# Two-layer block: recurrence with routed experts, then attention with gated experts

A Trainium2 kernel in raw Bass, and a series of changes to it. Each change is traced through the code, then its result is given.

The first layer pushes `N` = 48 groups of four slot tiles through a pipeline: SyncE loads rows, TensorE transposes and multiplies, ScalarE copies and activates, and VectorE forms the hidden products while it normalises sequence pairs for the second layer between groups. The second layer loops over 16 sequences, with scores, exponentials and values beside a top-2 expert network whose gates are prepared in the batches of `BATCHES`. Pairs that the expert loop does not normalise are normalised inside this second loop, at the iterations that `NORM_AT` names; their mix and, but for the first sum of pair 3, their expert sums run there in the iterations just before. PSUM banks and single SBUF buffers such as `mg`, `mth`, `pr` and `f_sb` are reused from iteration to iteration. All order between engines comes from counting semaphores, and `Chain` marks order dependent instructions on one engine.

## The inputs

The reference program's inputs, by name, type and shape:

~~~text
L0_attn_x: float32 [16, 256, 128]
L0_attn_phazor: float32 [128, 2]
L0_attn_phazor_init: float32 [128, 2]
L0_attn_last_conv_re: float32 [128]
L0_attn_last_conv_im: float32 [128]
L0_ffn_router_w: float32 [128, 32]
L0_ffn_w_gate: float32 [32, 128, 96]
L0_ffn_w_up: float32 [32, 128, 96]
L0_ffn_w_down: float32 [32, 96, 128]
L0_ffn_sh_gate: float32 [128, 256]
L0_ffn_sh_up: float32 [128, 256]
L0_ffn_sh_down: float32 [256, 128]
L0_ffn_sh_gate_w: float32 [128, 1]
L1_attn_wq: float32 [128, 128]
L1_attn_bq: float32 [128]
L1_attn_wk: float32 [128, 128]
L1_attn_bk: float32 [128]
L1_attn_wv: float32 [128, 128]
L1_attn_bv: float32 [128]
L1_ffn_w_gate: float32 [8, 128]
L1_ffn_w_fc: float32 [8, 64, 128]
L1_ffn_w_proj: float32 [8, 128, 64]
~~~

## The kernel

This version passes the check below. Parts that the changes do not touch are left out, as marked.

~~~python
from contextlib import ExitStack
import concourse.bass as bass
from concourse import mybir
ALU = mybir.AluOpType
ACT = mybir.ActivationFunctionType
AX = mybir.AxisListType
F32 = mybir.dt.float32
BF16 = mybir.dt.bfloat16
I32 = mybir.dt.int32
U32 = mybir.dt.uint32
P = 128
SEQ = 256
NSEQ = 16
NT = NSEQ * SEQ // P
GT = 4
NG = NT // GT
GW = GT * P
E0, I0, TOP0 = 32, 96, 4
ISH = 256
E1, I1 = 8, 64
CH1 = E1 * I1 // P
NH = 2
HT = NT // NH
ST = -(-(HT * P * TOP0 + E0 * (P - 1)) // P // GT) * GT
SG = ST // GT
FSEQ = NSEQ // 2
VW = P + 1
NORM_AT = {2: 3, 4: 4, 6: 5, 8: 6, 10: 7}
BATCHES = ((0, 2), (2, 1), (3, 1), (4, 1), (5, 1), (6, 1), (7, 1))
BT = 8
EARLY = 2
EPS = 1e-5
FIRST = 2
SCALE = float(P) ** -0.5
class Chain:
    def __init__(self, eng, sem):
        self.eng, self.sem, self.n, self.base = eng, sem, 0, 0
    def mark(self, ins):
        self.n += 1
        ins.then_inc(self.sem, 1)
        return self.base + self.n
    def after(self, mark):
        self.eng.wait_ge(self.sem, mark)
    def link(self, ins):
        self.after(self.mark(ins))
    def link_beside(self, step, count):
        done = [0]
        def link(ins):
            m = self.mark(ins)
            if done[0] < count:
                step(done[0])
                done[0] += 1
            self.after(m)
        return link
def turned(b):
    return NORM_AT.get(b)
def summed(b):
    for ahead in (2, 1):
        if b > 0 and turned(b + ahead) is not None:
            return 2 * turned(b + ahead) + 2 - ahead
    return None
def gated(b):
    if b in (-1, 0):
        return b + 1
    for k, (first, count) in enumerate(BATCHES[2:], 2):
        if turned(b - 2) == first + count - 1:
            return k
    return None
def batch_of(b):
    for k, (first, count) in enumerate(BATCHES):
        if first <= b // 2 < first + count:
            return k, b - 2 * first
def rsqrt_steps(nc, link, y, v, h):
    w = y.shape[-1]
# ... lines 75 to 82 left out
def build(nc, x, phazor, phazor_init, last_re, last_im, router_w, w_gate, w_up, w_down, sh_gate, sh_up,
          sh_down, sh_gate_w, wq, bq, wk, bk, wv, bv, w_gate1, w_fc, w_proj, out):
    slot_rows = [nc.dram_tensor(f"slot_rows{r}", [ST * P, P], F32, kind="Internal").ap() for r in range(NH)]
    expert_rows = [nc.dram_tensor(f"expert_rows{r}", [ST * P, P], F32, kind="Internal").ap() for r in range(NH)]
# ... lines 87 to 91 left out
    with ctx:
        def sb(name, shape, dt=F32):
            return ctx.enter_context(nc.sbuf_tensor(name, shape, dt))
        def sem(name):
            return ctx.enter_context(nc.semaphore(name))
# ... lines 97 to 211 left out
        ps = ctx.enter_context(nc.psum_tensor("ps", [P, 8, 512], F32))
        def bank(n, width=512):
            return ps[:, n, 0:width]
        x_in = [sem(f"x_in{g}") for g in range(NG)]
# ... lines 216 to 278 left out
        d_vs = sem("d_vs")
        d_hg = sem("d_hg")
        d_gd = sem("d_gd")
        d_gth = sem("d_gth")
# ... lines 283 to 287 left out
        d_s = sem("d_s")
        d_nmx = sem("d_nmx")
        biases = sem("biases")
        parts_zero = sem("parts_zero")
        d_p = sem("d_p")
        d_pT = sem("d_pT")
        d_pTs = sem("d_pTs")
        d_o = sem("d_o")
        d_os = sem("d_os")
        d_rden = sem("d_rden")
        d_moe = sem("d_moe")
        d_mth = sem("d_mth")
        d_fin = sem("d_fin")
        stored = [sem(f"stored{u}") for u in range(2)]
        N_W = 12
        N_FILL = 6
        RANKS_AFTER, IDS_AFTER = 2, 6
        N = NH * SG
        def half_starts(n):
            return n % SG == 0
        def half_ends(n):
            return n % SG == SG - 1
        def turned_s(n):
            b = EARLY - 1 + n // 2
            return b if n and n % 2 == 0 and b < NSEQ else None
        def norm_step(n):
            since = n - (NH * SG + 1 - 5 * FSEQ // 2)
            return (since // 5, since % 5) if since >= 0 else (0, -1)
        def down_bank(n):
            return 0 if n == N - 1 else 6
        block = ctx.enter_context(nc.Block())
        @block.sync
        def _(sp):
            for t, (a, b, src) in enumerate(((0, 2, phazor), (2, 4, phazor_init),
                                             (4, 5, last_re.rearrange("(d a) -> d a", a=1)),
                                             (5, 6, last_im.rearrange("(d a) -> d a", a=1)))):
# ... lines 324 to 351 left out
            for r in range(NH):
# ... lines 353 to 356 left out
                if r == 0:
                    sp.dma_start(w_gu[:, :, 0:I0], w_gate.rearrange("e h i -> h e i")).then_inc(we_in, 16)
                    sp.dma_start(w_gu[:, :, I0:2 * I0], w_up.rearrange("e h i -> h e i")).then_inc(we_in, 16)
                    sp.dma_start(w_dn[:].rearrange("i (e h) -> i e h", e=E0),
                                 w_down.rearrange("e i h -> i e h")).then_inc(we_in, 16)
            def store(r, it, slot):
                sp.wait_ge(e_out, r * SG + it + 1)
                sp.dma_start(expert_groups[r][bass.ds(it, 1), :, :].rearrange("a p n -> (a p) n"),
                             eo[slot]).then_inc(e_stored[slot], 16)
            def load(r, it, slot):
                if not (isinstance(it, int) and it < 4 and r == 0):
                    sp.wait_ge(e_xT, r * SG + it - 4 + 1)
                sp.dma_start(rows[slot], slot_groups[r][bass.ds(it, 1), :, :]
                             .rearrange("a p n -> (a p) n")).then_inc(rows_in[slot], 16)
            LAG = 7
            for r in range(NH):
                if r:
                    for it in range(SG - LAG, SG - 2):
                        store(r - 1, it, it % 4)
                sp.wait_ge(sent[r], 16 * HT * TOP0)
                for it in range(8):
                    if r and it in (2, 3):
                        store(r - 1, SG - 4 + it, it)
                    load(r, it, it % 4)
                    if it >= LAG:
                        store(r, it - LAG, (it - LAG) % 4)
                with sp.Fori(2, SG // 4) as i:
                    for s in range(4):
                        load(r, i * 4 + s, s)
                        store(r, i * 4 + s - LAG, (s - LAG) % 4)
            def store_out(b, u):
                sp.wait_ge(d_fin, b + 1)
                sp.dma_start(out_rows[bass.ds(b, 1), :, :, :].rearrange("a p t d -> (a p) t d"),
                             fin[u]).then_inc(stored[u], 16)
            for it in range(SG - LAG, SG):
                store(NH - 1, it, it % 4)
            with sp.Fori(0, NSEQ // 2 - 1) as i:
                for u in range(2):
# ... lines 395 to 400 left out
        def _(pool):
# ... lines 402 to 422 left out
            def scaled(dst, table, by):
                return g.tensor_scalar(dst, table, by, None, ALU.mult)
            def cmul(re, im, ar, ai, br, bi, t0, t1):
                scaled(re, ar, br)
                scaled(im, ai, br)
                scaled(t0, ai, bi)
                chain.link(scaled(t1, ar, bi))
                g.tensor_tensor(re, re, t0, ALU.subtract)
                return g.tensor_tensor(im, im, t1, ALU.add)
# ... lines 432 to 457 left out
            for b in range(NSEQ):
                r = b // (NSEQ // NH)
                if b % (NSEQ // NH) == 0:
                    for u in range(4):
                        pool.wait_ge(e_stored[u], 16 * (r + 1) * SG // 4)
                if b >= 4:
                    pool.wait_ge(c_f, b - 3)
# ... lines 465 to 470 left out
        def _(pe):
# ... lines 472 to 496 left out
            def tile_ids(r):
                pe.wait_ge(ex_ready, r + 1)
                pe.transpose(ps[0:1, 7, 0:ST], tile_ex[0:ST, :], ident[0:ST, 0:ST]).then_inc(exT_row, 1)
# ... lines 500 to 531 left out
            pe.wait_ge(wT_sb, 4)
            def shared_in(it, u, first=False):
                if not first:
                    pe.wait_ge(sh_hid, it - 1)
# ... lines 536 to 552 left out
            def turn_s(b):
                pe.wait_ge(recurred, b + 1)
                if not (isinstance(b, int) and b == 0):
                    pe.wait_ge(s_tok, b)
                for j in range(2):
                    mm = pe.transpose(ps[:, 7, j * P:(j + 1) * P], s_rec[:, j * P:(j + 1) * P], ident[:])
                mm.then_inc(s_ps, 1)
            HS = NSEQ // NH
# ... lines 561 to 583 left out
            def ids(at):
                _, v = nc.values_load_multi_w_load_instructions(
                    tile_expert[0:1, bass.ds(at, GT)], engines=[mybir.EngineType.PE], min_val=0, max_val=E0 - 1,
                    skip_runtime_bounds_check_because="VectorE clamps the ids to E0 - 1")
                return v
            def rows_T(n, slot, fills, first=False):
                pe.wait_ge(rows_in[slot], fills * 16)
                if not first:
                    pe.wait_ge(e_xTs, n)
                for j in range(GT):
                    mm = pe.transpose(ps[:, 0, j * P:(j + 1) * P], rows[slot][:, j * P:(j + 1) * P], ident[:])
                mm.then_inc(e_xT, 1)
            def act_T(n, u, first=False):
                pe.wait_ge(e_act, n + 1)
                if not first:
                    pe.wait_ge(e_aTs, n)
                for j in range(GT):
                    mm = pe.transpose(ps[0:I0, 5, j * P:(j + 1) * P], act[u][:, j, :], ident[:])
                mm.then_inc(e_aT, 1)
            def down(n, u, e, first=False):
                pe.wait_ge(e_aTs, n + 1)
                if not first and n < N - 1:
                    pe.wait_ge(e_out, n)
                for j in range(GT):
                    mm = pe.matmul(ps[:, down_bank(n), j * P:(j + 1) * P], actT[u][:, j * P:(j + 1) * P],
                                   w_dn[:, bass.ds(e[j] * P, P)], start=True, stop=True)
                mm.then_inc(e_dn, 1)
            def gate_up(n, u, e, first=False):
                pe.wait_ge(e_xTs, n + 1)
                if not first:
                    pe.wait_ge(e_act, n - 1)
                for j in range(GT):
                    mm = pe.matmul(ps[:, 1 + 2 * u + j // 2, (j % 2) * 256:(j % 2) * 256 + 2 * I0],
                                   exT[u][:, j * P:(j + 1) * P],
                                   w_gu[:, bass.ds(e[j], 1), :].rearrange("p a n -> p (a n)"),
                                   start=True, stop=True)
                mm.then_inc(e_gu, 1)
            def turn_xn(p):
                pe.wait_ge(c_xn, p + 1)
                for j in range(4):
                    mm = pe.transpose(ps[:, 7, j * P:(j + 1) * P], xn1[:, j, :], ident[:])
                mm.then_inc(c_xnT, 1)
            def gate_logits(p):
                pe.wait_ge(c_xn_kept, p + 1)
                for j in range(4):
                    mm = pe.matmul(ps[:, 7, 2 * SEQ - (4 - j) * E1:2 * SEQ - (3 - j) * E1],
                                   xn_tok[:, p * 4 + j, :], g1T[:], start=True, stop=True)
                return mm
            def turn_between(p):
                if p:
                    pe.wait_ge(c_lgs, p)
                turn_xn(p)
            def logits_between(p):
                gate_logits(p).then_inc(c_lg, 1)
            def first_products():
                pe.wait_ge(biases, 2)
                pe.wait_ge(c_lgs, FSEQ // 2 - 1)
                pe.wait_ge(e_act, N - 1)
                project(0)
                values(0)
            def start_half(n):
                rows_T(n, n % 4, n // 4 + 1, n == 0)
                rows_T(n + 1, (n + 1) % 4, (n + 1) // 4 + 1)
                gate_up(n, n % 2, ids(n * GT), n == 0)
# ... lines 648 to 661 left out
            def turned_rows(b):
                return xn_tok[:, b * 2:b * 2 + 2, :]
            def project(b):
                pe.wait_ge(c_xn_kept, b // 2 + 1)
                if b:
                    pe.wait_ge(d_nmx, b)
                pe.matmul(ps[:, 6 if b else 1, 0:SEQ], w1T[:, 0:P], turned_rows(b), start=True, stop=True).then_inc(d_qk, 1)
            def values(b):
                if b:
                    pe.wait_ge(d_vs, b)
                for j in range(2):
                    pe.matmul(ps[:, 7, j * VW:(j + 1) * VW], ones_bf[:], bv_rows[:], start=True, stop=False)
                    mm = pe.matmul(ps[:, 7, j * VW:(j + 1) * VW], turned_rows(b)[:, j, :], w1T[:, P:P + VW],
                                   start=False, stop=True)
                mm.then_inc(d_v, 1)
            for n in range(N):
                q, step = norm_step(n)
                turn = None
                if turned_s(n) is not None:
                    turn = lambda: turn_s(turned_s(n))
                if q and step == 1:
                    turn = lambda: turn_between(q - 1)
                if q and step == 2:
                    turn = lambda: logits_between(q - 1)
                if n == N - 1:
                    turn = first_products
                if half_starts(n):
                    start_half(n)
                stage_e(n, turn)
            def expert_sum(b, u, first):
                pe.wait_ge(d_hs, b + 1)
                if not first:
                    pe.wait_ge(d_fin, b)
                for j in range(2):
                    for c in range(CH1):
                        mm = pe.matmul(ps[:, 3, j * P:(j + 1) * P], hg[u][:, c, j * P:(j + 1) * P], prT[:, c, :],
                                       start=(c == 0), stop=(c == CH1 - 1))
                mm.then_inc(d_moe, 1)
            def turn_gates(k):
                pe.wait_ge(d_gate, k + 1)
                for j in range(4 * BATCHES[k][1]):
                    mm = pe.matmul(ps[:, j // 4, (j % 4) * P:(j % 4 + 1) * P],
                                   gate_parts[:, j, :, :].rearrange("p a e -> p (a e)"), ident_bf[:],
                                   start=True, stop=True)
                mm.then_inc(d_gT, 1)
            pe.wait_ge(sel_in, 32)
            pe.wait_ge(biases, 2)
            def scores(b):
                pe.wait_ge(d_qks, b + 1)
                for j in range(2):
                    mm = pe.matmul(ps[:, 6, j * SEQ:(j + 1) * SEQ], key_of[:, j * P:(j + 1) * P], turned_rows(b),
                                   start=True, stop=True)
                mm.then_inc(d_s, 1)
            def hidden_of(b):
                if b:
                    pe.wait_ge(d_hg, b)
                for c in range(CH1):
                    mm = pe.matmul(ps[:, 4 + c // 2, (c % 2) * SEQ:(c % 2 + 1) * SEQ], fcT[:, c, :], turned_rows(b),
                                   start=True, stop=True)
                mm.then_inc(d_h, 1)
            def turn_shares(b):
                pe.wait_ge(d_p, b + 1)
                if b:
                    pe.wait_ge(d_os, b)
                for k in range(2):
                    for j in range(2):
                        mm = pe.transpose(ps[:, 2, k * SEQ + j * P:k * SEQ + (j + 1) * P],
                                          pr[:, j, k * P:(k + 1) * P], ident[:])
                mm.then_inc(d_pT, 1)
            def spread_gates(b, batch, place):
                pe.wait_ge(d_gTs, batch + 1)
                for c in range(CH1):
                    mm = pe.matmul(ps[:, c // 2, (c % 2) * SEQ:(c % 2 + 1) * SEQ], expert_sel[:, c, :],
                                   gT[batch % 2][:, place * SEQ:(place + 1) * SEQ], start=True, stop=True)
                mm.then_inc(d_gb, 1)
            def output(b, u):
                pe.wait_ge(d_pTs, b + 1)
                for j in range(2):
                    for k in range(2):
                        mm = pe.matmul(ps[:, 2, j * P:(j + 1) * P], pT[:, k, j * P:(j + 1) * P],
                                       v_sb[u][:, k, 0:P], start=(k == 0), stop=(k == 1))
                mm.then_inc(d_o, 1)
            pe.wait_ge(e_out, N - 1)
            scores(0)
            pe.wait_ge(e_act, N)
            hidden_of(0)
            pe.wait_ge(e_out, N)
            for b in range(NSEQ):
                u = b % 2
                if b:
                    hidden_of(b)
                if b:
                    pe.wait_ge(d_hs, b)
                batch, place = batch_of(b)
                if b + 1 < NSEQ:
                    project(b + 1)
                if turned(b - 2) is not None:
                    gate_logits(turned(b - 2))
                if b:
                    expert_sum(b - 1, 1 - u, b == 1)
                if place == 0:
                    turn_gates(batch)
                if b + 1 < NSEQ:
                    values(b + 1)
                turn_shares(b)
                spread_gates(b, batch, place)
                if b + 1 < NSEQ:
                    scores(b + 1)
                if turned(b - 1) is not None:
                    pe.wait_ge(d_vs, b + 2)
                    turn_xn(turned(b - 1))
                output(b, u)
            expert_sum(NSEQ - 1, 1, False)
        @block.scalar
        def _(sc):
            a = nc.scalar
            chain = Chain(sc, act_link)
            sc.wait_ge(mag_ready, 1)
            sc.wait_ge(pool_c, 7)
            a.activation(cs[:, 4:5], cs[:, 3:4], ACT.Exp).then_inc(exp_ready, 1)
            a.activation(decay_t1[:], iota_t1[:], ACT.Exp, scale=cs[:, 3:4]).then_inc(exp_ready, 1)
            sc.wait_ge(exp_ready, 1)
            steps = iota_t1[:].rearrange("p (a t) -> p a t", a=1).to_broadcast([P, 2, SEQ])
            chain.link(a.activation(decay[:], steps, ACT.Identity, bias=cs[:, 4:5], scale=0.0))
            a.activation(decay[:, :, 0:1], steps[:, :, 0:1], ACT.Copy, scale=0.0).then_inc(decay_ready, 1)
            def copy_logits(it):
                sc.wait_ge(lg_ps, it + 1)
                a.copy(logits[:, it * GT:(it + 1) * GT, :].rearrange("p t e -> p (t e)"),
                       bank(2 + it % 2, GT * (E0 + 1))).then_inc(lg_sb, 1)
            def exp_top(r):
                sc.wait_ge(tw_in, r + 1)
                a.activation(tw[:], tw[:], ACT.Exp).then_inc(tw_exp, 1)
            def copy_half(r):
                for it in range(r * NG // NH, (r + 1) * NG // NH):
                    sc.wait_ge(xT_ps, it + 1)
                    a.copy(xnT[:, it * GW:(it + 1) * GW], bank(it % 2)).then_inc(xT_sb, 1)
                    if it % (NG // NH):
                        copy_logits(it - 1)
# ... lines 800 to 805 left out
            sc.wait_ge(wT_ps, 4)
            a.copy(w1T[:], bank(2, 2 * P + 2)).then_inc(wT_sb, 1)
            a.copy(fcT[:].rearrange("p a b -> p (a b)"), bank(3)).then_inc(wT_sb, 1)
            a.copy(prT[:].rearrange("p a b -> p (a b)"), bank(4)).then_inc(wT_sb, 1)
            a.copy(g1T[:], bank(5, E1))
            a.copy(bv_all, ps[0:3, 5, P:P + VW]).then_inc(wT_sb, 1)
            def stage_s(it, u):
                sc.wait_ge(sh_ps, it + 1)
                if it >= 2:
                    sc.wait_ge(sh_hid, it - 1)
                a.activation(hs_t[u][:].rearrange("p a t -> p (a t)"), bank(2 * u), ACT.Silu).then_inc(sh_silu, 1)
            def copy_s(b):
                sc.wait_ge(s_ps, b + 1)
                a.copy(xnT[:, bass.ds(b * SEQ, SEQ)], ps[:, 7, 0:SEQ]).then_inc(s_tok, 1)
# ... lines 820 to 827 left out
            def copy_xT(n, u):
                sc.wait_ge(e_xT, n + 1)
                if not (isinstance(n, int) and n < 2):
                    sc.wait_ge(e_gu, n - 1)
                a.copy(exT[u], bank(0)).then_inc(e_xTs, 1)
            def silu_gate(n, u):
                sc.wait_ge(e_gu, n + 1)
# ... lines 835 to 839 left out
            def copy_out(n, slot, rnd):
                sc.wait_ge(e_dn, n + 1)
                if not (isinstance(rnd, int) and rnd == 0):
                    sc.wait_ge(e_stored[slot], rnd * 16)
                a.copy(eo[slot], bank(down_bank(n))).then_inc(e_out, 1)
            for r in range(NH):
                sc.wait_ge(filled[r], 16 * N_FILL)
            def copy_aT(n, u):
                sc.wait_ge(e_aT, n + 1)
                if not (isinstance(n, int) and n < 2):
                    sc.wait_ge(e_dn, n - 1)
                a.copy(actT[u][:], ps[0:I0, 5, :]).then_inc(e_aTs, 1)
            def silu_f(p):
                sc.wait_ge(c_f, 2 * p + 2)
                a.activation(f_act, f_sb, ACT.Silu).then_inc(c_fact, 1)
            def copy_xn(p):
                sc.wait_ge(c_xnT, p + 1)
                a.copy(xn_tok[:, bass.ds(p * 4, 4), :].rearrange("p a d -> p (a d)"), bank(7)).then_inc(c_xn_kept, 1)
            def copy_gate_logits(p):
                a.copy(lg1[:, bass.ds(p * 4, 4), :].rearrange("p a e -> p (a e)"),
                       ps[:, 7, 2 * SEQ - 4 * E1:2 * SEQ]).then_inc(c_lgs, 1)
            def logits_between(p, count):
                sc.wait_ge(c_lg, count)
                copy_gate_logits(p)
            def start_half(n):
                copy_xT(n, n % 2)
                copy_xT(n + 1, (n + 1) % 2)
                silu_gate(n, n % 2)
            def stage_e(n, turn=None, after=None):
# ... lines 869 to 877 left out
                if half_ends(n):
                    copy_out(n, n % 4, n // 4)
                if after is not None:
                    after()
            def shift_projected(b):
                sc.wait_ge(d_qk, b + 1)
                if b:
                    sc.wait_ge(d_s, b)
                a.activation(key_of, ps[:, 6 if b else 1, 0:SEQ], ACT.Identity, bias=w1T[:, 2 * P + 1:2 * P + 2],
                             scale=-SCALE).then_inc(d_qks, 1)
            def keep_values(b, u):
                sc.wait_ge(d_v, b + 1)
                if b >= 2:
                    sc.wait_ge(d_o, b - 1)
                a.copy(v_sb[u], ps[:, 7, 0:2 * VW].rearrange("p (a d) -> p a d", a=2)).then_inc(d_vs, 1)
            def first_kept():
                sc.wait_ge(biases, 2)
                shift_projected(0)
                keep_values(0, 0)
            def tanh_gates(k):
                sc.wait_ge(d_gd, k + 1)
                a.activation(gth[:], gd[:], ACT.Tanh, scale=0.5).then_inc(d_gth, 1)
            for n in range(N):
                q, step = norm_step(n)
                turn = after = None
                if turned_s(n) is not None:
                    turn = lambda: copy_s(turned_s(n))
                if q == 0 and step == 0:
                    sc.wait_ge(sent[0], 16 * HT * TOP0)
                if q and step == 1:
                    turn = lambda: copy_xn(q - 1)
                if q and step == 2:
                    turn = lambda: logits_between(q - 1, q)
                if step == 2 and q < FSEQ // 2 - 1:
                    after = lambda: silu_f(q)
                if step == 0 and q == FSEQ // 2 - 1:
                    after = lambda: tanh_gates(0)
                if n == N - 1:
                    turn = first_kept
                    sc.wait_ge(sent[1], 16 * HT * TOP0)
                if half_starts(n):
                    start_half(n)
                stage_e(n, turn, after)
            def tanh_f(p):
                sc.wait_ge(c_f, 2 * p + 2)
                a.activation(f_act, f_sb, ACT.Tanh, scale=0.5).then_inc(c_fact, 1)
            def tanh_moe(b, first):
                sc.wait_ge(d_moe, b + 1)
                if not first:
                    sc.wait_ge(d_fin, b)
                a.activation(mth[:], bank(3, SEQ), ACT.Tanh, scale=0.5).then_inc(d_mth, 1)
            def weigh_output(b, u):
                sc.wait_ge(d_rden, b + 1)
                sc.wait_ge(d_o, b + 1)
                if b >= 2:
                    sc.wait_ge(d_fin, b - 1)
                for j in range(2):
                    last = a.activation(o_sb[u][:, j, :], ps[:, 2, j * P:(j + 1) * P], ACT.Copy,
                                        scale=rden[:, j:j + 1])
                last.then_inc(d_os, 1)
            sc.wait_ge(biases, 2)
            for b in range(NSEQ):
                u = b % 2
                sc.wait_ge(d_nmx, b + 1)
                for j in range(2):
                    last = a.activation(pr[:, j, :], pr[:, j, :], ACT.Exp,
                                        bias=nmx[:, j:j + 1], scale=-1.0, accum_out=den[:, j:j + 1])
                last.then_inc(d_p, 1)
                if b + 1 < NSEQ:
                    shift_projected(b + 1)
                sc.wait_ge(d_h, b + 1)
                if b >= 2:
                    sc.wait_ge(d_moe, b - 1)
                a.activation(hg[u], ps[:, 4:6, :].rearrange("p a (b n) -> p (a b) n", b=2),
                             ACT.Gelu).then_inc(d_hg, 1)
                batch, place = batch_of(b)
                if place == 0:
                    sc.wait_ge(d_gT, batch + 1)
                    n = BATCHES[batch][1]
                    a.copy(gT[batch % 2][:, 0:n * 2 * SEQ],
                           ps[:, 0:n, :].rearrange("p a n -> p (a n)")).then_inc(d_gTs, 1)
                sc.wait_ge(d_pT, b + 1)
                a.copy(pT[:].rearrange("p a b -> p (a b)"), bank(2)).then_inc(d_pTs, 1)
                if turned(b - 2) is not None:
                    sc.wait_ge(d_v, b + 2)
                    copy_gate_logits(turned(b - 2))
                if b + 1 < NSEQ:
                    keep_values(b + 1, 1 - u)
                if b:
                    tanh_moe(b - 1, b == 1)
                if b and gated(b - 1) is not None:
                    tanh_gates(gated(b - 1))
                if turned(b + 1) is not None:
                    tanh_f(turned(b + 1))
                if turned(b - 1) is not None:
                    copy_xn(turned(b - 1))
                weigh_output(b, u)
            tanh_moe(NSEQ - 1, False)
        @block.vector
        def _(dve):
# ... lines 978 to 985 left out
            def row_stats(t):
                if t % GT == 0:
                    dve.wait_ge(x_in[t // GT], 16)
                return v.bn_stats(stats[:, t, :], x_tok[:, t, :])
# ... lines 990 to 1086 left out
            def shared_hidden(it):
# ... lines 1088 to 1091 left out
                v.tensor_tensor(hs_h[u][:].rearrange("p a t -> p (a t)"), hs_t[u][:].rearrange("p a t -> p (a t)"),
                                bank(2 * u + 1), ALU.mult).then_inc(sh_hid, 1)
            def shared_gated(it):
                dve.wait_ge(sh_dn, it + 1)
                v.tensor_tensor(sh_tok[:, it * 2:it * 2 + 2, :],
                                ps[:, 4 + it % 2, 0:SEQ].rearrange("p (a d) -> p a d", a=2),
                                sh_gate_t[:, it * 2:it * 2 + 2].rearrange("p (n a) -> p n a", a=1)
                                .to_broadcast([P, 2, P]), ALU.mult).then_inc(sh_done, 1)
            def shared_step(it):
                shared_hidden(it)
                if it % HS:
                    shared_gated(it - 1)
            def twice(row):
                return row.rearrange("p (a t) -> p a t", a=1).to_broadcast([P, 2, SEQ])
# ... lines 1106 to 1120 left out
            def split_biases():
                dve.wait_ge(wT_sb, 4)
                v.tensor_scalar(w1T[:, 2 * P:2 * P + 2], w1T[:, 2 * P:2 * P + 2], -SCALE, None,
                                ALU.mult).then_inc(biases, 1)
                link(v.tensor_scalar(bv_all[:, P:VW], bv_all[:, P:VW], -SCALE, None, ALU.mult))
                with nc.allow_low_precision("three bfloat16 parts hold a float32 exactly"):
                    link(v.tensor_copy(bv_parts[:, 0, :], bv_all))
                    link(v.tensor_tensor(bv_rest, bv_all, bv_parts[:, 0, :], ALU.subtract))
                    link(v.tensor_copy(bv_parts[:, 1, :], bv_rest))
                    link(v.tensor_tensor(bv_parts[:, 2, :], bv_rest, bv_parts[:, 1, :], ALU.subtract))
                    link(v.memset(bv_rows[:], 0.0))
                    link(v.tensor_scalar(bv_rows[0:3, :], bv_parts[:, 0, :], ident[0:3, 0:1], None, ALU.mult))
                    for k in (1, 2):
                        last = v.scalar_tensor_tensor(out=bv_rows[0:3, :], in0=bv_parts[:, k, :],
                                                    scalar=ident[0:3, k:k + 1], in1=bv_rows[0:3, :],
                                                    op0=ALU.mult, op1=ALU.add)
                        if k == 1:
                            link(last)
                    last.then_inc(biases, 1)
            HS = NSEQ // NH
# ... lines 1141 to 1162 left out
            def hidden(n, u):
                dve.wait_ge(e_sg, n + 1)
                if not (isinstance(n, int) and n < 2):
                    dve.wait_ge(e_aT, n - 1)
                v.tensor_tensor(act[u][:].rearrange("p (a b) i -> p a b i", a=2),
                                sg[u][:].rearrange("p (a b) i -> p a b i", a=2),
                                ps[:, 1 + 2 * u:3 + 2 * u, :].rearrange("p a (b i) -> p a b i", b=2)[:, :, :, I0:2 * I0],
                                ALU.mult).then_inc(e_act, 1)
            def sum_step(b, n, marks):
# ... lines 1172 to 1182 left out
                elif j:
                    ins.then_inc(c_f, 1)
            def sum_experts(b):
                marks = []
                for n in range(2 * TOP0):
                    sum_step(b, n, marks)
            def row(b, j):
                return x_tok[:, b * 2 + j, :]
            def mix(p, tanh):
                dve.wait_ge(c_fact, p + 1)
                if tanh:
                    link(v.scalar_tensor_tensor(out=f_sb, in0=f_act, scalar=1.0, in1=f_sb, op0=ALU.add, op1=ALU.mult))
                dve.wait_ge(s_tok, NSEQ)
                link(v.tensor_tensor(f_sb, f_sb if tanh else f_act, xnT[:, p * 2 * SEQ:(p + 1) * 2 * SEQ]
                                     .rearrange("p (a d) -> p a d", d=P), ALU.mult))
                xb = x_tok[:, p * 4:(p + 1) * 4, :]
                link(v.scalar_tensor_tensor(out=xb, in0=f_sb, scalar=0.5 if tanh else 1.0, in1=xb,
                                            op0=ALU.mult, op1=ALU.add))
            def stats1(p):
                for j in range(4):
                    last = v.bn_stats(st1[:, j, :], row(p * 2, j))
                link(last)
                for j in range(4):
                    last = v.bn_aggr(mv1[:, j, :], st1[:, j, :])
                link(last)
            def rstd1(beside=None):
                marks = []
                lk = link if beside is None else chain.link_beside(lambda n: sum_step(beside, n, marks), 2 * TOP0)
                lk(v.tensor_scalar(v1[:], mv1[:, :, 1], EPS, None, ALU.add))
                rsqrt_steps(nc, lk, r1[:], v1[:], t1[:])
            def norm1(p):
                if p:
                    dve.wait_ge(c_xnT, p)
                for j in range(4):
                    last = v.tensor_scalar(xn1[:, j, :], row(p * 2, j), mv1[:, j, 0:1], r1[:, j:j + 1],
                                           ALU.subtract, ALU.mult)
                last.then_inc(c_xn, 1)
            def each(w, nt):
                return w.rearrange("p (t a) -> p t a", a=1).to_broadcast([P, nt, E1])
            def top_gates(k):
                first, count = BATCHES[k]
                nt = 4 * count
                dve.wait_ge(c_lgs, first + count)
                for t in range(nt):
                    last = v.max(g8[:, t, :], lg1[:, 4 * first + t, :])
                link(last)
                for t in range(nt):
                    last = v.max_index(g8_i[:, t, :], g8[:, t, :], lg1[:, 4 * first + t, :])
                link(last)
                v.tensor_tensor(gd[:, 0:nt], g8[:, 0:nt, 0], g8[:, 0:nt, 1], ALU.subtract).then_inc(d_gd, 1)
                link(v.tensor_copy(g8_f[:, 0:nt, :], g8_i[:, 0:nt, 0:2]))
            def make_gates(k):
                nt = 4 * BATCHES[k][1]
                experts = iota_e[:, 0:E1].rearrange("p (a e) -> p a e", a=1).to_broadcast([P, nt, E1])
                ga, gb, pa = gates[:, 0:nt, :], gates2[:, 0:nt, :], gate_parts[:, 0:nt, :, :]
                v.tensor_tensor(ga, experts, each(g8_f[:, 0:nt, 0], nt), ALU.is_equal)
                link(v.tensor_tensor(gb, experts, each(g8_f[:, 0:nt, 1], nt), ALU.is_equal))
                dve.wait_ge(d_gth, k + 1)
                v.tensor_scalar(gw2[:, 0:nt, 0], gth[:, 0:nt], 0.5, 0.5, ALU.mult, ALU.add)
                link(v.tensor_scalar(gw2[:, 0:nt, 1], gth[:, 0:nt], -0.5, 0.5, ALU.mult, ALU.add))
                v.tensor_tensor(ga, ga, each(gw2[:, 0:nt, 0], nt), ALU.mult)
                link(v.tensor_tensor(gb, gb, each(gw2[:, 0:nt, 1], nt), ALU.mult))
                link(v.tensor_tensor(ga, ga, gb, ALU.add))
                if k:
                    dve.wait_ge(d_gT, k)
                else:
                    dve.wait_ge(parts_zero, 1)
                with nc.allow_low_precision("three bfloat16 parts hold a float32 exactly"):
                    link(v.tensor_copy(pa[:, :, 0, :], ga))
                    link(v.tensor_tensor(ga, ga, pa[:, :, 0, :], ALU.subtract))
                    link(v.tensor_copy(pa[:, :, 1, :], ga))
                    v.tensor_tensor(pa[:, :, 2, :], ga, pa[:, :, 1, :], ALU.subtract).then_inc(d_gate, 1)
            hidden(0, 0)
            for n in range(N):
                q, step = norm_step(n)
                b = turned_s(n + 1)
                if b is not None:
                    recurrence(b, 0)
                elif turned_s(n) is not None:
                    recurrence(turned_s(n), 1)
                if q and step == 0:
                    norm1(q - 1)
                if q == FSEQ // 2 - 1 and step == 0:
                    top_gates(0)
                if step == 1:
                    sum_experts(2 * q)
                if q < FSEQ // 2 - 1:
                    if step == 2:
                        sum_experts(2 * q + 1)
                    if step == 3:
                        mix(q, False)
                        stats1(q)
                    if step == 4:
                        rstd1()
                if n == SG - 1:
                    split_biases()
                if n + 1 < N:
                    hidden(n + 1, (n + 1) % 2)
            def finish(b, u, first, used):
                dve.wait_ge(d_mth, b + 1)
                link(v.scalar_tensor_tensor(out=mg[:].rearrange("p a d -> p (a d)"), in0=mth[:], scalar=1.0,
                                            in1=bank(3, SEQ), op0=ALU.add, op1=ALU.mult))
                dve.wait_ge(d_os, b + 1)
                link(v.tensor_tensor(mg[:], mg[:], o_sb[u][:], ALU.mult))
                if not first:
                    dve.wait_ge(stored[u], 16 * used)
                v.scalar_tensor_tensor(out=fin[u], in0=mg[:], scalar=0.5, in1=x_tok[:, bass.ds(b * 2, 2), :],
                                       op0=ALU.mult, op1=ALU.add).then_inc(d_fin, 1)
            def least(b, u):
                dve.wait_ge(d_s, b + 1)
                dve.wait_ge(d_vs, b + 1)
                for j in range(2):
                    last = v.tensor_scalar(pr[:, j, :], ps[:, 6, j * SEQ:(j + 1) * SEQ], v_sb[u][:, j, P:VW], None,
                                           ALU.add, ALU.min, accum_out=nmx[:, j:j + 1])
                last.then_inc(d_nmx, 1)
            def gate_hidden(b, u):
                dve.wait_ge(d_gb, b + 1)
                dve.wait_ge(d_hg, b + 1)
                v.tensor_tensor(hg[u], hg[u], ps[:, 0:2, :].rearrange("p a (b n) -> p (a b) n", b=2),
                                ALU.mult).then_inc(d_hs, 1)
            make_gates(0)
            least(0, 0)
            for b in range(NSEQ):
                u = b % 2
                if turned(b) is not None:
                    stats1(turned(b))
                    rstd1(summed(b))
                elif summed(b) is not None:
                    sum_experts(summed(b))
                dve.wait_ge(d_p, b + 1)
                if b:
                    dve.wait_ge(d_os, b)
                v.reciprocal(rden[:], den[:]).then_inc(d_rden, 1)
                gate_hidden(b, u)
                if b + 1 < NSEQ:
                    least(b + 1, 1 - u)
                if b:
                    finish(b - 1, 1 - u, b <= 2, (b - 1) // 2)
                if b and gated(b - 1) is not None:
                    make_gates(gated(b - 1))
                if gated(b) is not None:
                    top_gates(gated(b))
                if turned(b) is not None:
                    norm1(turned(b))
                if turned(b + 1) is not None:
                    mix(turned(b + 1), True)
            finish(NSEQ - 1, 1, False, NSEQ // 2 - 1)
_INS = ['L0_attn_x', 'L0_attn_phazor', 'L0_attn_phazor_init', 'L0_attn_last_conv_re', 'L0_attn_last_conv_im',
        'L0_ffn_router_w', 'L0_ffn_w_gate', 'L0_ffn_w_up', 'L0_ffn_w_down', 'L0_ffn_sh_gate', 'L0_ffn_sh_up',
        'L0_ffn_sh_down', 'L0_ffn_sh_gate_w', 'L1_attn_wq', 'L1_attn_bq', 'L1_attn_wk', 'L1_attn_bk',
        'L1_attn_wv', 'L1_attn_bv', 'L1_ffn_w_gate', 'L1_ffn_w_fc', 'L1_ffn_w_proj']
_OUTS = [((NSEQ, SEQ, P), 'float32')]
def kernel(**inputs):
    import numpy as _np
    import concourse.bacc as _bacc
    from concourse import mybir as _mybir
    from concourse.bass_utils import run_bass_kernel_spmd as _run
    nc = _bacc.Bacc("TRN2", target_bir_lowering=False, num_devices=1)
    arrays, args = {}, []
    for name in _INS:
        a = _np.ascontiguousarray(inputs[name])
        arrays[f"in_{name}_dram"] = a
        args.append(nc.dram_tensor(f"in_{name}_dram", a.shape, _mybir.dt.from_np(a.dtype), kind="ExternalInput").ap())
    for i, (shape, dtype) in enumerate(_OUTS):
        dt = _mybir.dt.from_np(_np.dtype(dtype))
        args.append(nc.dram_tensor(f"out_{i}_dram", shape, dt, kind="ExternalOutput").ap())
# ... lines 1349 to 1353 left out
~~~

## The check

Each version is built for the chip and then run in the instruction-level simulator with its race detector on. The run must end, and the outputs must be finite and agree with the reference within bounds. A version can fail by a data race (a PSUM bank conflict among them), a semaphore race, a deadlock, NaN or inf, wrong values, a read of memory that it has not written, or a refusal by the build. The simulator fills memory that was never written with NaN and refuses most reads of bytes that still belong to an earlier tile.

## Change 1, to the kernel above

~~~diff
--- before.py
+++ after.py
@@ -298,6 +298,7 @@
         d_moe = sem("d_moe")
         d_mth = sem("d_mth")
         d_fin = sem("d_fin")
+        d_moe_read = sem("d_moe_read")
         stored = [sem(f"stored{u}") for u in range(2)]
         N_W = 12
         N_FILL = 6
@@ -691,7 +692,7 @@
             def expert_sum(b, u, first):
                 pe.wait_ge(d_hs, b + 1)
                 if not first:
-                    pe.wait_ge(d_fin, b)
+                    pe.wait_ge(d_moe_read, b)
                 for j in range(2):
                     for c in range(CH1):
                         mm = pe.matmul(ps[:, 3, j * P:(j + 1) * P], hg[u][:, c, j * P:(j + 1) * P], prT[:, c, :],
@@ -748,7 +749,7 @@
             pe.wait_ge(e_out, N)
             for b in range(NSEQ):
                 u = b % 2
-                if b:
+                if b and not u:
                     hidden_of(b)
                 if b:
                     pe.wait_ge(d_hs, b)
@@ -770,6 +771,8 @@
                 if turned(b - 1) is not None:
                     pe.wait_ge(d_vs, b + 2)
                     turn_xn(turned(b - 1))
+                if not u:
+                    hidden_of(b + 1)
                 output(b, u)
             expert_sum(NSEQ - 1, 1, False)
         @block.scalar
@@ -894,6 +897,20 @@
                 sc.wait_ge(biases, 2)
                 shift_projected(0)
                 keep_values(0, 0)
+            def exponentials(b):
+                sc.wait_ge(d_nmx, b + 1)
+                for j in range(2):
+                    last = a.activation(pr[:, j, :], pr[:, j, :], ACT.Exp,
+                                        bias=nmx[:, j:j + 1], scale=-1.0, accum_out=den[:, j:j + 1])
+                last.then_inc(d_p, 1)
+                if b + 1 < NSEQ:
+                    shift_projected(b + 1)
+            def gelu(b, u):
+                sc.wait_ge(d_h, b + 1)
+                if b >= 2:
+                    sc.wait_ge(d_moe, b - 1)
+                a.activation(hg[u], ps[:, 4:6, :].rearrange("p a (b n) -> p (a b) n", b=2),
+                             ACT.Gelu).then_inc(d_hg, 1)
             def tanh_gates(k):
                 sc.wait_ge(d_gd, k + 1)
                 a.activation(gth[:], gd[:], ACT.Tanh, scale=0.5).then_inc(d_gth, 1)
@@ -924,7 +941,7 @@
             def tanh_moe(b, first):
                 sc.wait_ge(d_moe, b + 1)
                 if not first:
-                    sc.wait_ge(d_fin, b)
+                    sc.wait_ge(d_moe_read, b)
                 a.activation(mth[:], bank(3, SEQ), ACT.Tanh, scale=0.5).then_inc(d_mth, 1)
             def weigh_output(b, u):
                 sc.wait_ge(d_rden, b + 1)
@@ -938,18 +955,12 @@
             sc.wait_ge(biases, 2)
             for b in range(NSEQ):
                 u = b % 2
-                sc.wait_ge(d_nmx, b + 1)
-                for j in range(2):
-                    last = a.activation(pr[:, j, :], pr[:, j, :], ACT.Exp,
-                                        bias=nmx[:, j:j + 1], scale=-1.0, accum_out=den[:, j:j + 1])
-                last.then_inc(d_p, 1)
-                if b + 1 < NSEQ:
-                    shift_projected(b + 1)
-                sc.wait_ge(d_h, b + 1)
-                if b >= 2:
-                    sc.wait_ge(d_moe, b - 1)
-                a.activation(hg[u], ps[:, 4:6, :].rearrange("p a (b n) -> p (a b) n", b=2),
-                             ACT.Gelu).then_inc(d_hg, 1)
+                if u:
+                    gelu(b, u)
+                    exponentials(b)
+                else:
+                    exponentials(b)
+                    gelu(b, u)
                 batch, place = batch_of(b)
                 if place == 0:
                     sc.wait_ge(d_gT, batch + 1)
@@ -1280,8 +1291,9 @@
                     hidden(n + 1, (n + 1) % 2)
             def finish(b, u, first, used):
                 dve.wait_ge(d_mth, b + 1)
-                link(v.scalar_tensor_tensor(out=mg[:].rearrange("p a d -> p (a d)"), in0=mth[:], scalar=1.0,
-                                            in1=bank(3, SEQ), op0=ALU.add, op1=ALU.mult))
+                v.scalar_tensor_tensor(out=mg[:].rearrange("p a d -> p (a d)"), in0=mth[:], scalar=1.0,
+                                       in1=bank(3, SEQ), op0=ALU.add, op1=ALU.mult).then_inc(d_moe_read, 1)
+                dve.wait_ge(d_moe_read, b + 1)
                 dve.wait_ge(d_os, b + 1)
                 link(v.tensor_tensor(mg[:], mg[:], o_sb[u][:], ALU.mult))
                 if not first:
@@ -1309,11 +1321,11 @@
                     rstd1(summed(b))
                 elif summed(b) is not None:
                     sum_experts(summed(b))
+                gate_hidden(b, u)
                 dve.wait_ge(d_p, b + 1)
                 if b:
                     dve.wait_ge(d_os, b)
                 v.reciprocal(rden[:], den[:]).then_inc(d_rden, 1)
-                gate_hidden(b, u)
                 if b + 1 < NSEQ:
                     least(b + 1, 1 - u)
                 if b:
~~~

The change adds a semaphore `d_moe_read` to release bank 3 and `mth` in place of `d_fin`, issues odd batches' `hidden_of` and `gelu` earlier, and puts `gate_hidden` ahead of the reciprocal. Two things are to be checked: whether `hidden_of(b + 1)` writes banks 4 and 5 only after `gelu(b)` has read them, and whether each `finish` writes `mg` only after the previous `finish` has read it.

`hidden_of` opens with `pe.wait_ge(d_hg, b)`, so `hidden_of(b + 1)` waits for `d_hg` at b + 1. `gelu(b)` adds that count once it has read banks 4 and 5, so the banks are free.

`finish` runs three VectorE instructions on `mg`: one writes it and raises `d_moe_read`, a linked multiply follows, and the last reads it and raises `d_fin`. `tanh_moe` used to wait for `d_fin`, so `d_mth` carried that last read. It now waits for `d_moe_read`, raised two instructions earlier.

`gated(13)`, `gated(14)`, `turned(14)`, `turned(15)` and `summed(15)` are None, so only `gate_hidden(15)` and a reciprocal separate `finish(13)` from `finish(14)`. The reciprocal's `d_os` count of 15 comes from `weigh_output(14)`, which waited for `d_fin` at 13, set by `finish(12)`. `d_p` at 16 rests on `least(15)`, ahead of `finish(13)`. The `d_hg` and `d_gb` counts that `gate_hidden(15)` waits for reach no further into `finish(13)` than `d_moe_read` at 14. `finish(14)` therefore writes `mg` unordered against `finish(13)`'s last read. The Trainium skill's TensorE page calls VectorE's queue strict FIFO, but the check does not take queue order for completion; it wants a wait or an explicit drain.

Verdict: it fails with a data race.

Result: the version failed with a data race.

~~~text
RaceCondition: Single-core race (core 0)
WRITE(mg) without proper synchronization with prior op READ(mg) which is DVE instruction #1063, but this WRITE is only synchronized with DVE instructions through #1062.
Prior Instruction I-9903 : DVE TensorScalarPtr wait:S[stored1]>=96 out=[dt.float32@raw_fc_set+256:[[512, 128], [1, 256]]] in=[dt.float32@mg_set:[[256, 128], [1, 256]], 0.5, dt.float32@x_tok_set+3328:[[4096, 128], [1, 256]]] op0=AluOpType.mult reverse0=False op1=AluOpType.add reverse1=False apply_transpose=False is_tensor_scalar_addr=False is_scalar_tensor_tensor=True is_tensor_tensor_scan=False negate_second_output=False  update:S[d_fin]++1
[cut]
~~~

## Change 2, to the kernel above

~~~diff
--- before.py
+++ after.py
@@ -298,6 +298,7 @@
         d_moe = sem("d_moe")
         d_mth = sem("d_mth")
         d_fin = sem("d_fin")
+        d_moe_read = sem("d_moe_read")
         stored = [sem(f"stored{u}") for u in range(2)]
         N_W = 12
         N_FILL = 6
@@ -691,7 +692,7 @@
             def expert_sum(b, u, first):
                 pe.wait_ge(d_hs, b + 1)
                 if not first:
-                    pe.wait_ge(d_fin, b)
+                    pe.wait_ge(d_moe_read, b)
                 for j in range(2):
                     for c in range(CH1):
                         mm = pe.matmul(ps[:, 3, j * P:(j + 1) * P], hg[u][:, c, j * P:(j + 1) * P], prT[:, c, :],
@@ -748,7 +749,7 @@
             pe.wait_ge(e_out, N)
             for b in range(NSEQ):
                 u = b % 2
-                if b:
+                if b and not u:
                     hidden_of(b)
                 if b:
                     pe.wait_ge(d_hs, b)
@@ -770,6 +771,8 @@
                 if turned(b - 1) is not None:
                     pe.wait_ge(d_vs, b + 2)
                     turn_xn(turned(b - 1))
+                if not u:
+                    hidden_of(b + 1)
                 output(b, u)
             expert_sum(NSEQ - 1, 1, False)
         @block.scalar
@@ -894,6 +897,20 @@
                 sc.wait_ge(biases, 2)
                 shift_projected(0)
                 keep_values(0, 0)
+            def exponentials(b):
+                sc.wait_ge(d_nmx, b + 1)
+                for j in range(2):
+                    last = a.activation(pr[:, j, :], pr[:, j, :], ACT.Exp,
+                                        bias=nmx[:, j:j + 1], scale=-1.0, accum_out=den[:, j:j + 1])
+                last.then_inc(d_p, 1)
+                if b + 1 < NSEQ:
+                    shift_projected(b + 1)
+            def gelu(b, u):
+                sc.wait_ge(d_h, b + 1)
+                if b >= 2:
+                    sc.wait_ge(d_moe, b - 1)
+                a.activation(hg[u], ps[:, 4:6, :].rearrange("p a (b n) -> p (a b) n", b=2),
+                             ACT.Gelu).then_inc(d_hg, 1)
             def tanh_gates(k):
                 sc.wait_ge(d_gd, k + 1)
                 a.activation(gth[:], gd[:], ACT.Tanh, scale=0.5).then_inc(d_gth, 1)
@@ -924,7 +941,7 @@
             def tanh_moe(b, first):
                 sc.wait_ge(d_moe, b + 1)
                 if not first:
-                    sc.wait_ge(d_fin, b)
+                    sc.wait_ge(d_moe_read, b)
                 a.activation(mth[:], bank(3, SEQ), ACT.Tanh, scale=0.5).then_inc(d_mth, 1)
             def weigh_output(b, u):
                 sc.wait_ge(d_rden, b + 1)
@@ -938,18 +955,12 @@
             sc.wait_ge(biases, 2)
             for b in range(NSEQ):
                 u = b % 2
-                sc.wait_ge(d_nmx, b + 1)
-                for j in range(2):
-                    last = a.activation(pr[:, j, :], pr[:, j, :], ACT.Exp,
-                                        bias=nmx[:, j:j + 1], scale=-1.0, accum_out=den[:, j:j + 1])
-                last.then_inc(d_p, 1)
-                if b + 1 < NSEQ:
-                    shift_projected(b + 1)
-                sc.wait_ge(d_h, b + 1)
-                if b >= 2:
-                    sc.wait_ge(d_moe, b - 1)
-                a.activation(hg[u], ps[:, 4:6, :].rearrange("p a (b n) -> p (a b) n", b=2),
-                             ACT.Gelu).then_inc(d_hg, 1)
+                if u:
+                    gelu(b, u)
+                    exponentials(b)
+                else:
+                    exponentials(b)
+                    gelu(b, u)
                 batch, place = batch_of(b)
                 if place == 0:
                     sc.wait_ge(d_gT, batch + 1)
@@ -1280,8 +1291,11 @@
                     hidden(n + 1, (n + 1) % 2)
             def finish(b, u, first, used):
                 dve.wait_ge(d_mth, b + 1)
-                link(v.scalar_tensor_tensor(out=mg[:].rearrange("p a d -> p (a d)"), in0=mth[:], scalar=1.0,
-                                            in1=bank(3, SEQ), op0=ALU.add, op1=ALU.mult))
+                if b:
+                    dve.wait_ge(d_fin, b)
+                v.scalar_tensor_tensor(out=mg[:].rearrange("p a d -> p (a d)"), in0=mth[:], scalar=1.0,
+                                       in1=bank(3, SEQ), op0=ALU.add, op1=ALU.mult).then_inc(d_moe_read, 1)
+                dve.wait_ge(d_moe_read, b + 1)
                 dve.wait_ge(d_os, b + 1)
                 link(v.tensor_tensor(mg[:], mg[:], o_sb[u][:], ALU.mult))
                 if not first:
@@ -1309,11 +1323,11 @@
                     rstd1(summed(b))
                 elif summed(b) is not None:
                     sum_experts(summed(b))
+                gate_hidden(b, u)
                 dve.wait_ge(d_p, b + 1)
                 if b:
                     dve.wait_ge(d_os, b)
                 v.reciprocal(rden[:], den[:]).then_inc(d_rden, 1)
-                gate_hidden(b, u)
                 if b + 1 < NSEQ:
                     least(b + 1, 1 - u)
                 if b:
~~~

The change releases bank 3 through a new semaphore `d_moe_read`, makes `finish` wait on `d_fin` before it writes `mg`, and issues odd batches' `hidden_of` and `gelu`, and every `gate_hidden`, earlier. Two things are to be checked: whether every write of `mg` follows the previous `finish`'s last read of it, and whether the reordered waits on `d_hg`, `d_gb` and `d_p` can all be met without a cycle.

The last instruction of `finish(b - 1)` reads `mg` and makes the b-th addition to `d_fin`. `finish(b)` passes `dve.wait_ge(d_fin, b)` before its first write, for b from 1 to 15. Inside one call, `dve.wait_ge(d_moe_read, b + 1)` puts that write ahead of the multiply, and `link` puts the multiply ahead of the last read. Each reuse of `mg` is ordered. Bank 3 and `mth` are free at `d_moe_read` = b too, because the instruction raising it reads both itself and had waited for `d_mth`.

`gate_hidden(b)` waits for `d_gb` from `spread_gates(b)`, which stands behind `turn_shares(b)` and its wait for `d_p` at b + 1, so the later `d_p` wait adds nothing. `exponentials(b)` needs `least(b)`; `turn_shares(b)` needs `weigh_output(b - 1)`, hence the previous reciprocal; `expert_sum(b - 1)` needs `finish(b - 2)`. All belong to earlier VectorE iterations. For odd b, `hidden_of(b)` is issued in iteration b - 1 and needs only `gelu(b - 1)`; for even b it heads iteration b. No cycle forms.

Verdict: it passes the check.

Result: the version passed the check.

## Change 3, to the kernel above

~~~diff
--- before.py
+++ after.py
@@ -25,8 +25,8 @@
 SG = ST // GT
 FSEQ = NSEQ // 2
 VW = P + 1
-NORM_AT = {2: 3, 4: 4, 6: 5, 8: 6, 10: 7}
-BATCHES = ((0, 2), (2, 1), (3, 1), (4, 1), (5, 1), (6, 1), (7, 1))
+NORM_AT = {-1: 3, 4: 4, 6: 5, 8: 6, 10: 7}
+BATCHES = ((0, 2), (2, 2), (4, 1), (5, 1), (6, 1), (7, 1))
 BT = 8
 EARLY = 2
 EPS = 1e-5
@@ -56,13 +56,13 @@
     return NORM_AT.get(b)
 def summed(b):
     for ahead in (2, 1):
-        if b > 0 and turned(b + ahead) is not None:
+        if b >= 0 and turned(b + ahead) is not None:
             return 2 * turned(b + ahead) + 2 - ahead
     return None
 def gated(b):
-    if b in (-1, 0):
-        return b + 1
-    for k, (first, count) in enumerate(BATCHES[2:], 2):
+    if b == -1:
+        return 0
+    for k, (first, count) in enumerate(BATCHES[1:], 1):
         if turned(b - 2) == first + count - 1:
             return k
     return None
@@ -908,7 +908,7 @@
                     turn = lambda: copy_xn(q - 1)
                 if q and step == 2:
                     turn = lambda: logits_between(q - 1, q)
-                if step == 2 and q < FSEQ // 2 - 1:
+                if (step == 2 and n < N - 2) or n == N - 1:
                     after = lambda: silu_f(q)
                 if step == 0 and q == FSEQ // 2 - 1:
                     after = lambda: tanh_gates(0)
@@ -1266,18 +1266,19 @@
                     top_gates(0)
                 if step == 1:
                     sum_experts(2 * q)
-                if q < FSEQ // 2 - 1:
-                    if step == 2:
-                        sum_experts(2 * q + 1)
-                    if step == 3:
-                        mix(q, False)
-                        stats1(q)
-                    if step == 4:
-                        rstd1()
+                if step == 2:
+                    sum_experts(2 * q + 1)
+                if step == 3:
+                    mix(q, False)
+                    stats1(q)
+                if step == 4:
+                    rstd1()
                 if n == SG - 1:
                     split_biases()
                 if n + 1 < N:
                     hidden(n + 1, (n + 1) % 2)
+            rstd1()
+            norm1(FSEQ // 2 - 1)
             def finish(b, u, first, used):
                 dve.wait_ge(d_mth, b + 1)
                 link(v.scalar_tensor_tensor(out=mg[:].rearrange("p a d -> p (a d)"), in0=mth[:], scalar=1.0,
~~~

The change moves pair 3's second expert sum, mix and normalisation from the attention loop to the end of the expert loop and just behind it, and merges pairs 2 and 3 into one gate batch. Two things are to be checked: whether `silu_f(3)` and `mix(3, False)` each get their counts of `c_f` and `c_fact` without a cycle, and whether `gated` and `BATCHES` give `turn_gates` every batch before its first use.

`norm_step(46)` is (3, 2) and `norm_step(47)` is (3, 3). At n = 46 VectorE runs `sum_experts(7)`, bringing `c_f` to 8, and then `hidden(47, 1)`. At n = 47 it waits in `mix(3, False)` for `c_fact` at 4. ScalarE's `silu_f(3)` is the `after` of n = 47, behind `first_kept` and `copy_out(47)`. `first_products` needs `c_lgs` at 3, whose third addition is `logits_between(2, 3)` at n = 46, and `copy_out(47)` needs `hidden(47, 1)`, already issued. Neither needs `mix`, so `c_f` 8, `silu_f(3)`, `c_fact` 4 and `mix(3, False)` follow in one direction. `norm1(3)` then waits for `c_xnT` at 3 from n = 45 and raises `c_xn` to 4 for `turn_xn(3)` in iteration 0.

`turned(-1)` is 3 = 2 + 2 - 1, so `gated(1)` is 1. `top_gates(1)` waits for `c_lgs` at 4, which `copy_gate_logits(3)` supplies in iteration 1. `make_gates(1)` runs in iteration 2 and `turn_gates(1)` in iteration 4. Batches 2 to 5 are made in iterations 7, 9, 11 and 13 and turned in 8, 10, 12 and 14.

Verdict: it passes the check.

Result: the version passed the check.

## Change 4, to the kernel above

~~~diff
--- before.py
+++ after.py
@@ -25,8 +25,8 @@
 SG = ST // GT
 FSEQ = NSEQ // 2
 VW = P + 1
-NORM_AT = {2: 3, 4: 4, 6: 5, 8: 6, 10: 7}
-BATCHES = ((0, 2), (2, 1), (3, 1), (4, 1), (5, 1), (6, 1), (7, 1))
+NORM_AT = {-1: 3, 4: 4, 6: 5, 8: 6, 10: 7}
+BATCHES = ((0, 2), (2, 2), (4, 1), (5, 1), (6, 1), (7, 1))
 BT = 8
 EARLY = 2
 EPS = 1e-5
@@ -56,7 +56,7 @@
     return NORM_AT.get(b)
 def summed(b):
     for ahead in (2, 1):
-        if b > 0 and turned(b + ahead) is not None:
+        if b >= 0 and turned(b + ahead) is not None:
             return 2 * turned(b + ahead) + 2 - ahead
     return None
 def gated(b):
~~~

The change moves pair 3's entry in `NORM_AT` from key 2 to key -1, merges pairs 2 and 3 into one entry of `BATCHES`, and lets `summed` accept batch 0. Two things are to be checked: whether the batch numbers `gated` returns match `BATCHES` and the `c_lgs` counts `top_gates` waits for, and whether VectorE runs `norm1(3)`, so that `c_xn` reaches the count `turn_xn(3)` waits for.

`gated(0)` returns 1, and `BATCHES[1]` is now (2, 2), so `top_gates(1)` in VectorE's iteration 0 waits for `c_lgs` at 4. From `BATCHES[2:]`, k = 2 is (4, 1), matched by `turned(4)` at b = 6, so the numbers agree. The expert loop supplies three additions to `c_lgs`, for pairs 0 to 2. The fourth is `copy_gate_logits(3)` in ScalarE's iteration 1, where `turned(-1)` is 3.

VectorE calls `norm1(q - 1)` for pairs 0 to 2, and `norm1(turned(b))` for b from 0, where the keys 4, 6, 8 and 10 give pairs 4 to 7. Key -1 is never reached there, so `norm1(3)` is not issued; `sum_experts(7)` and `mix` of pair 3 are missing as well.

In iteration 0 TensorE stops in `turn_xn(3)` with `c_xn` at 3 against 4. ScalarE stops in `copy_xn(3)`, needing `c_xnT` at 4 from that transpose. VectorE stops in `top_gates(1)`, whose fourth `c_lgs` lies behind `copy_xn(3)`. The next `norm1` lies behind `top_gates(1)`, so the circle is closed.

Verdict: it deadlocks.

Result: the version deadlocked.

~~~text
DeadlockException: Deadlock detected!
simulate(): machine quiescent with 53 timeline(s) still parked — deadlock:
  core 0 I-1116: parked on SemWait { wait: SyncWait { sync_type: semaphore, id: 171, ant_name: Some("c_f"), wait_mode: sem_ge_imm, wait_value: Some(8), wait_reg: None }, receive_overhead_ns: 8 }
  core 0 I-6071: parked on DeviceAcquire { device: Engine { engine: PE, component: WAIT_STAGE }, role: OTHER, parts: DeviceParts { mask: 65535, mode: 0 } }
  core 0 I-6071: parked on SemWait { wait: SyncWait { sync_type: semaphore, id: 173, ant_name: Some("c_xn"), wait_mode: sem_ge_imm, wait_value: Some(4), wait_reg: None }, receive_overhead_ns: 29 }
  core 0 I-6072: parked on DeviceAcquire { device: Engine { engine: PE, component: WAIT_STAGE }, role: OTHER, parts: DeviceParts { mask: 65535, mode: 0 } }
[cut]
~~~

## Change 5, on top of change 2

~~~diff
--- before.py
+++ after.py
@@ -1318,11 +1318,6 @@
             least(0, 0)
             for b in range(NSEQ):
                 u = b % 2
-                if turned(b) is not None:
-                    stats1(turned(b))
-                    rstd1(summed(b))
-                elif summed(b) is not None:
-                    sum_experts(summed(b))
                 gate_hidden(b, u)
                 dve.wait_ge(d_p, b + 1)
                 if b:
@@ -1337,7 +1332,11 @@
                 if gated(b) is not None:
                     top_gates(gated(b))
                 if turned(b) is not None:
+                    stats1(turned(b))
+                    rstd1(summed(b))
                     norm1(turned(b))
+                elif summed(b) is not None:
+                    sum_experts(summed(b))
                 if turned(b + 1) is not None:
                     mix(turned(b + 1), True)
             finish(NSEQ - 1, 1, False, NSEQ // 2 - 1)
~~~

The change moves `stats1`, `rstd1` and `sum_experts` from the start of VectorE's attention iteration to its end, after `finish`, `make_gates` and `top_gates`. Two things are to be checked: whether every wait now ahead of `sum_experts` is met without `tanh_f` having passed its `c_f` wait, and whether `f_sb`, `mv1` and `r1` are complete before `mix` and `norm1` read them.

`tanh_f` runs in ScalarE's iterations 1, 3, 5, 7 and 9, after `keep_values(b + 1, 1 - u)`, `tanh_moe(b - 1, b == 1)` and `tanh_gates(gated(b - 1))`. Ahead of `sum_experts` VectorE now waits for `d_hg`, `d_gb` and `d_p` at b + 1, `d_os` at b, `d_s` and `d_vs` at b + 2, `d_mth` at b, `d_gth`, `d_gT`, `c_lgs` and `stored`, beside its own `d_fin` and `d_moe_read`. ScalarE gives `d_p`, `d_hg`, `c_lgs`, `d_vs`, `d_mth` and `d_gth` earlier in the same iteration. `d_os` at b comes from `weigh_output(b - 1)`, and `scores(b + 1)` needs `shift_projected(b + 1)` inside `exponentials(b)`. `d_gb` follows `turn_shares(b)`, the `d_gT` count was raised by `turn_gates` in an earlier iteration, and `stored` follows an earlier `finish`. No wait needs `tanh_f` passed, so the sum runs and releases it.

At odd b `sum_experts(summed(b))` is sum 2p + 1, and `mix(p, True)` follows it. `mix` waits for `c_fact` at p + 1, and `tanh_f(p)` raises it after `c_f` at 2p + 2, so both halves of `f_sb` are complete. At even b `stats1` ends in `link(last)`, which completes `mv1`. `rstd1` hands `rsqrt_steps` the function `lk`, and both forms of `lk`, plain `link` at b = 10 and otherwise the `link` that `link_beside` returns, end in `self.after`, so `r1` precedes `norm1`.

Verdict: it passes the check.

Result: the version passed the check.
